# PSUM placement of the second convolution's per-item products, and the PE and Vector hand-off over them

A Trainium2 kernel in raw Bass, reviewed for correctness before it was run.

## The reference

~~~python
import numpy as np
import jax
import jax.numpy as jnp
def _softmax(x, axis=-1):
    return jax.nn.softmax(x, axis=axis)
def _gelu(x):
    return jax.nn.gelu(x, approximate=True)
def _silu(x):
    return jax.nn.silu(x)
def _sigmoid(x):
    return jax.nn.sigmoid(x)
def _layernorm(x, axis=-1, eps=1e-05):
    m = jnp.mean(x, axis=axis, keepdims=True)
    v = jnp.var(x, axis=axis, keepdims=True)
    return (x - m) / jnp.sqrt(v + eps)
def _scatter_add(tgt, idx, src, axis=0):
    return tgt.at[idx].add(src)
def _segment_sum(src, seg, n):
    return jax.ops.segment_sum(src, seg, n)
kernel_name = 'mk_gnn_ffn_d2_gnn_r8_d787f3'
def setup_inputs(seed: int=0):
    np.random.seed(seed)
    _w = jnp.asarray
    def _rec_inputs():
        import jax
        import jax.numpy as jnp
        _gk = jax.random.key(seed)
        x = -0.0003713 + 1 * jax.random.normal(jax.random.fold_in(_gk, 1), (6250, 256), jnp.float32)
        _s = jax.random.randint(jax.random.fold_in(_gk, 2), (50000,), 0, 6250, jnp.int32)
        _d = jax.random.randint(jax.random.fold_in(_gk, 3), (50000,), 0, 6250, jnp.int32)
        _loop = jnp.arange(6250, dtype=jnp.int32)
        src = jnp.concatenate([_s, _d, _loop])
        dst = jnp.concatenate([_d, _s, _loop])
        _o = jnp.argsort(dst, stable=True)
        src = src[_o]
        dst = dst[_o]
        edge_weight = -7.32377e-05 + 0.176746 * jax.random.normal(jax.random.fold_in(_gk, 12), (106250,), jnp.float32)
        return (x, src, dst, edge_weight)
    x, src, dst, edge_weight = _rec_inputs()
    def _L0_gnn_setup():
        import jax, jax.numpy as jnp
        import numpy as np
        N_NODES = 6250
        NNZ = 200000
        D_FEAT = 256
        key = jax.random.key(seed)
        k_x, k_v, k_r, k_c = jax.random.split(key, 4)
        x = jax.random.normal(k_x, (N_NODES, D_FEAT), dtype=jnp.float32)
        std = 1.0 / np.sqrt(NNZ / N_NODES)
        values = jax.random.normal(k_v, (NNZ,), dtype=jnp.float32) * std
        row = jax.random.randint(k_r, (NNZ,), 0, N_NODES, dtype=jnp.int64)
        col = jax.random.randint(k_c, (NNZ,), 0, N_NODES, dtype=jnp.int64)
        return {'x': x, 'values': values, 'row': row, 'col': col}
    _L0_gnn_all = _L0_gnn_setup()
    _L0_gnn_in = {k: v for k, v in _L0_gnn_all.items() if k in ()}
    del _L0_gnn_all
    def _L0_ffn_setup():
        import jax, jax.numpy as jnp
        import numpy as np
        TOP_K = 2
        LN_EPS = 1e-05
        key = jax.random.key(seed)
        ks = jax.random.split(key, 8)
        B, S, D, E, H = (16, 1024, 256, 8, 1024)
        x = jax.random.normal(ks[0], (B, S, D), dtype=jnp.float32)
        Wr = jax.random.normal(ks[1], (D, E), dtype=jnp.float32) * 0.1
        br = jnp.zeros((E,), dtype=jnp.float32)
        ln_g = jnp.ones((E, D), dtype=jnp.float32)
        ln_b = jnp.zeros((E, D), dtype=jnp.float32)
        W1 = jax.random.normal(ks[2], (E, D, H), dtype=jnp.float32) * (1.0 / np.sqrt(D))
        b1 = jnp.zeros((E, H), dtype=jnp.float32)
        W2 = jax.random.normal(ks[3], (E, H, D), dtype=jnp.float32) * (1.0 / np.sqrt(H))
        b2 = jnp.zeros((E, D), dtype=jnp.float32)
        return {'x': x, 'Wr': Wr, 'br': br, 'ln_g': ln_g, 'ln_b': ln_b, 'W1': W1, 'b1': b1, 'W2': W2, 'b2': b2}
    _L0_ffn_all = _L0_ffn_setup()
    _L0_ffn_in = {k: v for k, v in _L0_ffn_all.items() if k in ('Wr', 'br', 'ln_g', 'ln_b', 'W1', 'b1', 'W2', 'b2')}
    del _L0_ffn_all
    def _L1_gnn_setup():
        import jax, jax.numpy as jnp
        import numpy as np
        N = 6250
        E = 200000
        D = 256
        H = 256
        EPS = 1e-05
        def _gcn_conv(x, src, dst, W, b):
            ones = jnp.ones((src.shape[0],), x.dtype)
            deg_out = jnp.maximum(jax.ops.segment_sum(ones, src, num_segments=N), 1.0)
            deg_in = jnp.maximum(jax.ops.segment_sum(ones, dst, num_segments=N), 1.0)
            h = x * (deg_out ** (-0.5))[:, None]
            h = h @ W
            m = jax.ops.segment_sum(h[src], dst, num_segments=N)
            return m * (deg_in ** (-0.5))[:, None] + b
        def _layer_norm(h, gamma, beta):
            mu = jnp.mean(h, axis=-1, keepdims=True)
            var = jnp.mean(jnp.square(h - mu), axis=-1, keepdims=True)
            return (h - mu) * jax.lax.rsqrt(var + EPS) * gamma + beta
        key = jax.random.key(seed)
        ks = jax.random.split(key, 9)
        x = jax.random.normal(ks[0], (N, D), jnp.float32)
        src = jax.random.randint(ks[1], (E,), 0, N)
        dst = jax.random.randint(ks[2], (E,), 0, N)
        W1 = jax.random.normal(ks[3], (D, H), jnp.float32) / np.sqrt(D).astype(np.float32)
        b1 = jnp.zeros((H,), jnp.float32)
        W2 = jax.random.normal(ks[4], (H, H), jnp.float32) / np.sqrt(H).astype(np.float32)
        b2 = jnp.zeros((H,), jnp.float32)
        gamma = jnp.ones((H,), jnp.float32)
        beta = jnp.zeros((H,), jnp.float32)
        return {'x': x, 'W1': W1, 'b1': b1, 'W2': W2, 'b2': b2, 'gamma': gamma, 'beta': beta, 'src': src, 'dst': dst}
    _L1_gnn_all = _L1_gnn_setup()
    _L1_gnn_in = {k: v for k, v in _L1_gnn_all.items() if k in ('W1', 'b1', 'W2', 'b2', 'gamma', 'beta')}
    del _L1_gnn_all
    def _L1_ffn_setup():
        import jax, jax.numpy as jnp
        import numpy as np
        B, S, D = (8, 512, 256)
        H = 4 * D
        CAPACITY = 0.5
        key = jax.random.key(seed)
        ks = jax.random.split(key, 6)
        x = jax.random.normal(ks[0], (B, S, D), dtype=jnp.float32)
        attention_mask = jnp.zeros((B, 1, 1, S), dtype=jnp.float32)
        wr = jax.random.normal(ks[1], (D, 1), dtype=jnp.float32) * 0.02
        br = jnp.zeros((1,), dtype=jnp.float32)
        w1 = jax.random.normal(ks[2], (D, H), dtype=jnp.float32) * 0.02
        b1 = jnp.zeros((H,), dtype=jnp.float32)
        w2 = jax.random.normal(ks[3], (H, D), dtype=jnp.float32) * 0.02
        b2 = jnp.zeros((D,), dtype=jnp.float32)
        return {'x': x, 'attention_mask': attention_mask, 'wr': wr, 'br': br, 'w1': w1, 'b1': b1, 'w2': w2, 'b2': b2}
    _L1_ffn_all = _L1_ffn_setup()
    _L1_ffn_in = {k: v for k, v in _L1_ffn_all.items() if k in ('attention_mask', 'wr', 'br', 'w1', 'b1', 'w2', 'b2')}
    del _L1_ffn_all
    return {'x': x, 'src': src, 'dst': dst, 'edge_weight': edge_weight, 'L0_ffn_Wr': _L0_ffn_in['Wr'], 'L0_ffn_br': _L0_ffn_in['br'], 'L0_ffn_ln_g': _L0_ffn_in['ln_g'], 'L0_ffn_ln_b': _L0_ffn_in['ln_b'], 'L0_ffn_W1': _L0_ffn_in['W1'], 'L0_ffn_b1': _L0_ffn_in['b1'], 'L0_ffn_W2': _L0_ffn_in['W2'], 'L0_ffn_b2': _L0_ffn_in['b2'], 'L1_gnn_W1': _L1_gnn_in['W1'], 'L1_gnn_b1': _L1_gnn_in['b1'], 'L1_gnn_W2': _L1_gnn_in['W2'], 'L1_gnn_b2': _L1_gnn_in['b2'], 'L1_gnn_gamma': _L1_gnn_in['gamma'], 'L1_gnn_beta': _L1_gnn_in['beta'], 'L1_ffn_attention_mask': _L1_ffn_in['attention_mask'], 'L1_ffn_wr': _L1_ffn_in['wr'], 'L1_ffn_br': _L1_ffn_in['br'], 'L1_ffn_w1': _L1_ffn_in['w1'], 'L1_ffn_b1': _L1_ffn_in['b1'], 'L1_ffn_w2': _L1_ffn_in['w2'], 'L1_ffn_b2': _L1_ffn_in['b2']}
def reference(x, src, dst, edge_weight, L0_ffn_Wr, L0_ffn_br, L0_ffn_ln_g, L0_ffn_ln_b, L0_ffn_W1, L0_ffn_b1, L0_ffn_W2, L0_ffn_b2, L1_gnn_W1, L1_gnn_b1, L1_gnn_W2, L1_gnn_b2, L1_gnn_gamma, L1_gnn_beta, L1_ffn_attention_mask, L1_ffn_wr, L1_ffn_br, L1_ffn_w1, L1_ffn_b1, L1_ffn_w2, L1_ffn_b2):
    import jax
    import jax.numpy as jnp
    def _L0_gnn_ref(x, values, row, col):
        import jax, jax.numpy as jnp
        import numpy as np
        N_NODES = 6250
        NNZ = 200000
        D_FEAT = 256
        msgs = values[:, None] * x[col]
        out = jax.ops.segment_sum(msgs, row, num_segments=N_NODES)
        return out
    def _L0_ffn_ref(x, Wr, br, ln_g, ln_b, W1, b1, W2, b2):
        import jax, jax.numpy as jnp
        import numpy as np
        TOP_K = 2
        LN_EPS = 1e-05
        B, S, D = x.shape
        N = B * S
        xt = x.reshape(N, D)
        logits = xt @ Wr + br
        probs = jax.nn.softmax(logits, axis=-1)
        top_p, top_idx = jax.lax.top_k(probs, TOP_K)
        weights = top_p / top_p.sum(axis=-1, keepdims=True)
        mu = xt.mean(axis=-1, keepdims=True)
        var = ((xt - mu) ** 2).mean(axis=-1, keepdims=True)
        xn = (xt - mu) * jax.lax.rsqrt(var + LN_EPS)
        xe = xn[None, :, :] * ln_g[:, None, :] + ln_b[:, None, :]
        h = jax.nn.gelu(jnp.einsum('end,edh->enh', xe, W1) + b1[:, None, :], approximate=False)
        y = jnp.einsum('enh,ehd->end', h, W2) + b2[:, None, :]
        y_tok = jnp.transpose(y, (1, 0, 2))
        sel = jnp.take_along_axis(y_tok, top_idx[:, :, None], axis=1)
        out = (weights[:, :, None] * sel).sum(axis=1)
        return out.reshape(B, S, D)
    def _L1_gnn_ref(x, W1, b1, W2, b2, gamma, beta, src, dst):
        import jax, jax.numpy as jnp
        import numpy as np
        N = 6250
        E = 200000
        D = 256
        H = 256
        EPS = 1e-05
        def _gcn_conv(x, src, dst, W, b):
            ones = jnp.ones((src.shape[0],), x.dtype)
            deg_out = jnp.maximum(jax.ops.segment_sum(ones, src, num_segments=N), 1.0)
            deg_in = jnp.maximum(jax.ops.segment_sum(ones, dst, num_segments=N), 1.0)
            h = x * (deg_out ** (-0.5))[:, None]
            h = h @ W
            m = jax.ops.segment_sum(h[src], dst, num_segments=N)
            return m * (deg_in ** (-0.5))[:, None] + b
        def _layer_norm(h, gamma, beta):
            mu = jnp.mean(h, axis=-1, keepdims=True)
            var = jnp.mean(jnp.square(h - mu), axis=-1, keepdims=True)
            return (h - mu) * jax.lax.rsqrt(var + EPS) * gamma + beta
        h = _gcn_conv(x, src, dst, W1, b1)
        h = jax.nn.relu(h)
        h = _gcn_conv(h, src, dst, W2, b2)
        h = _layer_norm(h, gamma, beta)
        return h
    def _L1_ffn_ref(x, attention_mask, wr, br, w1, b1, w2, b2):
        import jax, jax.numpy as jnp
        import numpy as np
        B, S, D = (8, 512, 256)
        H = 4 * D
        CAPACITY = 0.5
        b, s, d = x.shape
        weights = (jnp.einsum('bsd,do->bso', x, wr) + br)[..., 0]
        k = max(1, int(CAPACITY * s))
        kk = k - 1 if k > 1 else 1
        _, idx = jax.lax.top_k(weights, k)
        sel_idx = idx[:, :kk]
        sel = jnp.take_along_axis(x, sel_idx[:, :, None], axis=1)
        h = jax.nn.gelu(jnp.einsum('bkd,dh->bkh', sel, w1) + b1)
        y = jnp.einsum('bkh,hd->bkd', h, w2) + b2
        w_sel = jnp.take_along_axis(weights, sel_idx, axis=1)
        y = y * w_sel[..., None]
        batch_idx = jnp.arange(b)[:, None]
        processed = jnp.zeros_like(x).at[batch_idx, sel_idx].set(y)
        return processed + x
    x = x + _L0_gnn_ref(_layernorm(x, axis=-1), edge_weight, src, dst)
    x = x + _L0_ffn_ref(_layernorm(x, axis=-1)[None], L0_ffn_Wr, L0_ffn_br, L0_ffn_ln_g, L0_ffn_ln_b, L0_ffn_W1, L0_ffn_b1, L0_ffn_W2, L0_ffn_b2)[0]
    x = x + _L1_gnn_ref(_layernorm(x, axis=-1), L1_gnn_W1, L1_gnn_b1, L1_gnn_W2, L1_gnn_b2, L1_gnn_gamma, L1_gnn_beta, src, dst)
    x = x + _L1_ffn_ref(_layernorm(x, axis=-1)[None], L1_ffn_attention_mask, L1_ffn_wr, L1_ffn_br, L1_ffn_w1, L1_ffn_b1, L1_ffn_w2, L1_ffn_b2)[0]
    return x
_drawn_inputs = setup_inputs
def setup_inputs(seed=0):
    import zlib
    import numpy as np
    out = dict(_drawn_inputs(seed))
    spreads = {'L0_ffn_br': (0.0, 0.1),
     'L0_ffn_ln_g': (1.0, 0.2),
     'L0_ffn_ln_b': (0.0, 0.1),
     'L0_ffn_b1': (0.0, 0.1),
     'L0_ffn_b2': (0.0, 0.1),
     'L1_gnn_b1': (0.0, 0.1),
     'L1_gnn_b2': (0.0, 0.1),
     'L1_gnn_gamma': (1.0, 0.2),
     'L1_gnn_beta': (0.0, 0.1),
     'L1_ffn_b1': (0.0, 0.8),
     'L1_ffn_b2': (0.0, 0.8)}
    factors = {'L1_ffn_wr': 4.29, 'L1_ffn_w1': 8.0, 'L1_ffn_w2': 8.0}
    for name, (base, spread) in spreads.items():
        noise = np.random.default_rng([zlib.crc32(name.encode()), seed]).standard_normal(out[name].shape)
        drawn = base * np.exp(spread * noise) if base else spread * noise
        out[name] = jnp.asarray(drawn.astype(out[name].dtype))
    for name, factor in factors.items():
        out[name] = (out[name] * factor).astype(out[name].dtype)
    return out
~~~

## The kernel before

This version passed the check below.

Parts that the change does not touch are left out, as marked.

~~~python
import itertools
from contextlib import ExitStack
import concourse.bass as bass
from concourse import mybir
P = 128
ALU = mybir.AluOpType
ACT = mybir.ActivationFunctionType
F32 = mybir.dt.float32
BF16 = mybir.dt.bfloat16
I32 = mybir.dt.int32
I16 = mybir.dt.int16
AX = mybir.AxisListType
FAR = 1.0e6
EPS = 1.0e-5
IN_RANGE = "computed on the chip from counts, within its range for any input"
class Chain:
    def __init__(self, engine, sem):
        self.engine, self.sem, self.n, self.loop, self.k = engine, sem, 0, None, 0
    def __call__(self, instruction):
        instruction.then_inc(self.sem, 1)
        if self.loop is None:
            self.n += 1
# ... lines 23 to 34 left out
def gnn_program(nc, x, src, dst, edge_weight, Wr, br, ln_g, ln_b, W1, b1, W2, b2,
                gW1, gb1, gW2, gb2, gamma, beta, fwr, fbr, fw1, fb1, fw2, fb2, out):
    N, D = x.shape
    E = src.shape[0]
    NE, H = W1.shape[0], W1.shape[2]
    T = -(-N // P)
    LAST = N - (T - 1) * P
    KC = D // P
    HC = H // P
    NBLK = -(-E // P)
    TAIL = E - (NBLK - 1) * P
    U = 16
    UM = UC = 24
    U2 = 20
    NI = -(-(NBLK + T - 1) // U) * U
    ROUNDS = NI // U
    assert U == 16
    NIT = -(-NI // P)
    NIP = NIT * P
# ... lines 54 to 56 left out
    W = D + 2
    EC = 7 * P
    EP = -(-E // EC)
    FULL, PART = E // EC, E % EC
    assert 96 < FULL < EP < P and PART > 0
    CUTS = [40, 80]
    ENDS_AT = [c * EC for c in CUTS] + [E]
    COUNT = [EC * c for c in CUTS] + [EC * EP]
    NBS = [CUTS[0] * 7, (CUTS[1] - CUTS[0]) * 7, NBLK - CUTS[1] * 7]
    BASES = [0, (NBS[0] + 1) * P, (NBS[0] + NBS[1] + 2) * P]
    LENGTHS = [ENDS_AT[0], ENDS_AT[1] - ENDS_AT[0], E - ENDS_AT[1]]
    MSGS = BASES[2] + (NBS[2] + 1) * P
    FIRST = [NBS[0], NBS[0] + NBS[1]]
    MIX = [(f // 8, -(-(f + T - 1) // 8)) for f in FIRST]
    assert all(f % 8 == 0 and 8 * (b - a) <= 56 for f, (a, b) in zip(FIRST, MIX)) and MIX[0][1] < MIX[1][0]
    QUADS = [-(-(n + 2 * T - 1) // 4) for n in NBS]
    NQ = sum(QUADS)
    NPR = 2 * NQ
    GROUPS = [-(-2 * q // P) for q in QUADS]
    CH = 7
    NCH = T // CH
    assert CH * NCH == T
    PP = 2 * P
    NT = 2 * ((2 * N - NE) // PP + NE)
    KSEL = max(1, N // 2) - 1
    PAIRS_ = -(-T // 2)
    FPAD = T * P + 2 * P
    with ExitStack() as ctx:
        def sb(name, shape, dt=F32):
            return ctx.enter_context(nc.sbuf_tensor(name, shape, dt))
        def sem(name):
            return ctx.enter_context(nc.semaphore(name))
        def dram(name, shape, dt=F32):
            return nc.dram_tensor(name, shape, dt).ap()
# ... lines 91 to 98 left out
        WORK = 6700
        SMALL = 2496
# ... lines 101 to 105 left out
        IOTA = sb("iota", [P, P])
        IDENT = sb("ident", [P, P])
        ONES = sb("ones", [P, P])
        TRI = sb("tri", [P, P])
        TRIB = sb("trib", [P, 3, P], BF16)
        PT = sb("param_t", [P, P])
        WRS = sb("wrs", [P, KC, NE])
        B2B = sb("b2_rows", [P, NE * D])
        BRB = sb("brb", [P, NE + 1])
# ... lines 115 to 118 left out
        XACC = XACCf.rearrange("p (t d) -> p t d", d=D + 1)
        X = XACC[:, :, 0:D]
        W1B = [reg_a[:, k * KC * H:(k + 1) * KC * H].rearrange("p (c h) -> p c h", c=KC) for k in range(2)]
        XNf = reg_b[:, 0:T * D]
        XN = XNf.rearrange("p (t d) -> p t d", d=D)
        ACCf = reg_b[:, 0:T * (D + 1)]
        ACC = ACCf.rearrange("p (t d) -> p t d", d=D + 1)
# ... lines 126 to 129 left out
        DG = ta[:, 0:NIP].rearrange("p (k n) -> p k n", n=P)
        RF = ta[:, NIP:NIP + NIT * 2 * P].rearrange("p (k a j) -> p k a j", k=NIT, a=2)
        CD = work[:, 0:NIP]
        DREL = tables[:, 0:NIP]
        WT = tables[:, NIP:2 * NIP]
        SRCI = tables[:, 2 * NIP:3 * NIP].bitcast(I32)
        SB = tables[:, 3 * NIP:4 * NIP]
        OUT_OF = tables[:, 4 * NIP:5 * NIP]
        WRW = tables[:, 4 * NIP:4 * NIP + KC * P].rearrange("p (c n) -> p c n", c=KC)
        CSP = tables[:, 5 * NIP:5 * NIP + NPR]
        RELQ = tables[:, 5 * NIP + NPR:5 * NIP + NPR + 32]
# ... lines 141 to 148 left out
        ROW_D, ROW_SA, ROW_SB = rows[0:1, 0:NIP], rows[0:1, NIP:NIP + NPR], rows[0:1, NIP + NPR:NIP + 2 * NPR]
        ROW_C, ROW_N, ROW_L = (rows[0:1, a_:a_ + n_] for a_, n_ in
                               ((NIP + 2 * NPR, NI), (NIP + 2 * NPR + NI, NI // 4), (NIP + 2 * NPR + NI + NI // 4, NB4)))
        at = NIP + 2 * NPR + NI + NI // 4 + NB4
        ROW_R, ROW_P = rows[0:1, NIP:2 * NIP], rows[0:1, at:at + T]
        ROW_I = rows[0:1, at + T:at + 2 * T]
        ROW_CB = B2B[0:1, 0:NI].bitcast(I16)
        CB4 = ROW_CB.rearrange("p (g a j) -> p g a j", a=2, j=4)
        ROW_E, TILEI = B2B[0:1, NI:NI + NI // 8].bitcast(I16), B2B[0:1, NI + NI // 8:2 * NI + NI // 8].bitcast(I32)
# ... lines 158 to 166 left out
        DSTR, SRCR, DSTF, HIB, CMPD, CMPS, PADM, PADR, MASKS, PICK, FIXS = carve(0, EC + 2, EC, EC + 2, EC, EC // 2, EC // 2, W,
                                                                           3 * P, 3 * (EC // 2), 52, 104)
        DSTR, SRCR, PADR = DSTR.bitcast(I32), SRCR.bitcast(I32), PADR.bitcast(I32)
        HID, HIS = (a_.bitcast(BF16) for a_ in (HIB[:, 0:EC // 2], HIB[:, EC // 2:EC]))
        CMPD, CMPS = CMPD.bitcast(BF16), CMPS.bitcast(BF16)
        MASKS = [CMPD] + [MASKS[:, k * (EC // 2):(k + 1) * (EC // 2)].bitcast(BF16) for k in range(3)]
        PICK = PICK.bitcast(BF16)
        CMPS2 = DSTR.bitcast(BF16)[:, 0:EC]
        OHR = 20
        OHP = ta[:, 0:OHR * P].rearrange("p (s n) -> p s n", n=P)
        DIST = ta[:, OHR * P:(OHR + 8) * P].rearrange("p (s n) -> p s n", n=P)
        assert T * (D + 1) + (OHR + 8) * P <= NE * KC * H and OHR % 4 == 0 and NI % 4 == 0
        G, BOH8 = carve(0, UM * W, 2 * 246)
        G = G.rearrange("p (u w) -> p u w", w=W)
        GCf = work[:, 0:UC * (D + 1)]
        GC = GCf.rearrange("p (u w) -> p u w", w=D + 1)
        GC2 = work[:, 0:U2 * D].rearrange("p (u w) -> p u w", w=D)
        assert U2 * D >= 9 * T * NE + 4 * T and U2 * D + 4 * D <= WORK
        XT2 = work[:, U2 * D:U2 * D + 2 * D]
        XE2 = work[:, U2 * D + 2 * D:U2 * D + 4 * D].rearrange("p (c n) -> p c n", c=KC)
        HT2 = B2B[:, 0:HC * PP].rearrange("p (c n) -> p c n", c=HC)
        BOHP = [BOH8[:, k * 246:(k + 1) * 246].bitcast(BF16)[:, 0:10 * T].rearrange("p (j t) -> p j t", t=T) for k in range(2)]
        BOH8 = [b_[:, 1:10, :] for b_ in BOHP]
        OHT = ta[:, 0:8 * P].rearrange("p (s n) -> p s n", n=P)
        ROWB = ta[:, 8 * P:16 * P].bitcast(BF16).rearrange("p (k n) -> p k n", k=2)
        RANKS = ta[:, 16 * P:16 * P + 8 * T].rearrange("p (j t) -> p j t", t=T)
        RD = ta[:, 24 * P:24 * P + NIT * P // 2].bitcast(BF16).rearrange("p (k j) -> p k j", j=P)
        MIXT = tables[:, 5 * NIP + NPR + 32:5 * NIP + NPR + 32 + 8 * T].rearrange("p (j t) -> p j t", t=T)
        at = 5 * NIP + NPR + 32 + 8 * T
        PAIRS = tables[:, at:at + 246].bitcast(BF16)[:, 0:10 * T].rearrange("p (j t) -> p j t", t=T)
        FOURS = [tables[:, at + 246 + k * 196:at + 246 + (k + 1) * 196].bitcast(BF16).rearrange("p (j t) -> p j t", t=T)
# ... lines 198 to 200 left out
        QW = 4 * W
        CMPB = reg_b[:, T * D + 3 * P:T * D + 3 * P + NIT * NB4].rearrange("p (k g) -> p k g", g=NB4)
        ENDS = reg_b[:, T * D + 3 * P + NIT * NB4:T * D + 3 * P + (NIT + 1) * NB4]
        at = T * D + 3 * P + (NIT + 1) * NB4
        BLKF, BLKT = reg_b[0:1, at:at + NIP], reg_b[0:1, at + NIP:at + 2 * NIP].bitcast(I32)
        assert at + 2 * NIP <= NE * HC * D
        SOHS = ta[:, 16 * P + 8 * T:24 * P + 8 * T].rearrange("p (k s n) -> p k s n", k=2, n=P)
        SOHA = work[:, 0:8 * P].rearrange("p (k s n) -> p k s n", k=2, n=P)
        DISTA = work[:, 8 * P:16 * P].rearrange("p (k s n) -> p k s n", k=2, n=P)
        SROW = ta[:, 8 * P:8 * P + NIT * P].bitcast(I32).rearrange("p (k j) -> p k j", j=P)
        SROWF = ta[:, 0:NIT * P].rearrange("p (k j) -> p k j", j=P)
        BSRC = tables[:, 3 * NIP:4 * NIP].bitcast(I32)
        DGQ = reg_b[:, T * D:T * D + 3 * P].rearrange("p (k n) -> p k n", n=P)
        QG = [reg_b[:, T * D + k * QW:T * D + (k + 1) * QW] for k in range(3)] + [B2B[:, 0:QW]]
        QG += [work[:, 16 * P + k * QW:16 * P + (k + 1) * QW] for k in range(4)]
        assert 16 * P + 4 * QW <= WORK
        QG = [q_.rearrange("p (b w) -> p b w", w=W) for q_ in QG]
        assert T * D + 3 * QW <= NE * HC * D and QW <= NE * D
        XR, XT, ZB = carve(0, 2 * CH * D, 2 * D, 2 * D)
        XR = XR.rearrange("p (s t d) -> p s t d", s=2, d=D)
        XT = XT.rearrange("p (s c n) -> p s c n", s=2, c=KC)
        ZB = ZB.rearrange("p (s d) -> p s d", s=2)
        TE = T * NE
        LG, PR, EQ, OHB, TOT, INC, TI = carve(0, TE, TE, TE, 2 * TE, 2 * TE, 2 * TE, 4 * T)
        A_OH = work[:, 0:8 * P]
        at = 9 * TE + 4 * T
        B_OH, C_OH = work[:, at:at + 16 * NT], work[:, at + 16 * NT:at + 24 * NT]
        assert 8 * P <= 3 * TE and at + 24 * NT <= WORK
        C_OH = C_OH.rearrange("p (s n) -> p s n", s=8)
        A_OH = A_OH.rearrange("p (s n) -> p s n", s=8)
        B_OH = B_OH.rearrange("p (s n) -> p s n", s=8)
        IDT = INC[:, TE:TE + T]
        GT = INC[:, TE + T:TE + 3 * T].rearrange("p (s t) -> p s t", s=2)
        PR3, EQ3, LG3 = (a_.rearrange("p (t e) -> p t e", e=NE) for a_ in (PR, EQ, LG))
        OH1, OH2 = (OHB[:, k * TE:(k + 1) * TE].rearrange("p (t e) -> p t e", e=NE) for k in range(2))
        EXC, PA = TOT[:, 0:TE], TOT[:, TE:2 * TE].rearrange("p (t e) -> p t e", e=NE)
        HILO = TI[:, 0:4 * T].rearrange("p (h s t) -> p h s t", h=2, s=2)
        TII = EQ[:, 0:4 * T].bitcast(I32).rearrange("p (h s t) -> p h s t", h=2, s=2)
        HTB, GX, XE, YO, HS = carve(0, HC * PP, 2 * D, KC * PP, 4 * D, D)
        HT = [h_.rearrange("p (c n) -> p c n", c=HC) for h_ in (HTB, tables[:, 4096:4096 + HC * PP])]
        GX = GX.rearrange("p (h d) -> p h d", h=2)
        XE = XE.rearrange("p (c n) -> p c n", c=KC)
        YO = YO.rearrange("p (b h d) -> p b h d", b=2, h=2)
# ... lines 244 to 249 left out
        FBR = BRB[:, NE:NE + 1]
# ... lines 251 to 256 left out
        BOH = sm(26).bitcast(BF16)
        PIDX = sm(32).bitcast(I32)
        POS, JUNK = sm(8), sm(64)
        CNT = sm(104)
        START1, START2, BASE, DELTA1 = (sm(T + 1) for _ in range(4))
        TAIL_AT = 24 * P + NIT * P // 2
        START3, DELTA2 = (ta[:, TAIL_AT + k * (T + 1):TAIL_AT + (k + 1) * (T + 1)] for k in range(2))
        at = TAIL_AT + 2 * (T + 1)
        SEL = [ta[:, at + 56 * k:at + 56 * k + 8 * (MIX[k][1] - MIX[k][0])] for k in range(2)]
        STARTS, DELTA = [START1, START2, START3], [DELTA1, DELTA2]
        assert 24 * P + 8 * T <= TAIL_AT and at + 112 <= NE * KC * H - T * (D + 1)
        J14 = sm(NIT)
        ZERO = sm(2 * NT)
        MV = sm(4 * T).rearrange("p (s t k) -> p s t k", s=2, k=2)
        MV6 = sm(2 * 6 * CH).rearrange("p (s t k) -> p s t k", s=2, k=6)
        SQ, RS, NB = (sm(2 * T).rearrange("p (s t) -> p s t", s=2) for _ in range(3))
# ... lines 273 to 275 left out
        SGN = sm(T - 1)
        J7 = sm(NIT)
        ST, STI, BLF, ENF, NB49, INCL, OFF, KK, DK, TJ = (sm(T + 1) for _ in range(10))
        BSEL, KSL, ATB, ATK, ATC = (sm(NIT) for _ in range(5))
        BLKI = sm(NIT).bitcast(I32)
        STI = STI.bitcast(I32)
        VAL = sm(T)
        WV = sm(T)
        HITS = EQ[:, 0:7 * T].rearrange("p (k t) -> p k t", t=T)
        RM, PK = sm(T), sm(2 * T).rearrange("p (s t) -> p s t", s=2)
        DESC, TOFF, TLN, PB = (sm(NE) for _ in range(4))
        TILER, LESS, PERM = START2[:, 0:T], ENF[:, 0:T], sm(T)
        NBT, BLS, KEY, BLKS = DO, DI, T1, KSL.bitcast(I32)
        COL3, TILEC, ATT = sm(4), sm(1), sm(NIT)
        TLI = sm(NE).bitcast(I32)
        SC = sm(24)
        CNTS = sm(7)
        BITS, SOME = CNT[:, 0:77].bitcast(I32).rearrange("p (r k) -> p r k", k=7), START1[:, 0:T]
        MINUS_G, MINUS_F = sm(1), sm(1)
        EDGE = sm(3).bitcast(I32)
        EF, EI = sm(5), sm(3).bitcast(I32)
        DISORDER = sm(1).bitcast(I32)
        assert taken[0] <= SMALL, taken[0]
        BANKS = 8
        banks = ctx.enter_context(nc.psum_tensor("banks", [P, BANKS * 512], F32))
        ps = [banks[:, k * 512:(k + 1) * 512] for k in range(BANKS)]
        sems = {}
        def z(name):
            if name not in sems:
                sems[name] = ctx.enter_context(nc.semaphore(name))
# ... lines 306 to 314 left out
        POOL_ = mybir.EngineType.Pool
        PE_, DVE_, SP_, ACT_ = (mybir.EngineType.PE, mybir.EngineType.DVE, mybir.EngineType.SP,
                                mybir.EngineType.Activation)
        block = ctx.enter_context(nc.Block())
        NORMS = dict(ln0=("a", 0), ln1=("a", 1), ln3=("a", 2))
# ... lines 320 to 330 left out
        B_ACT = 5
        LN_A, LN_B = 3, 5
        CONST = 8
        ROW_AT = (2, 3, 4, 5, 10, 11, 12, 17, 18, 19, 24, 25, 26, 28)
        SUM_AT = [b + 4 for a, b in MIX]
        RATE = [6, 6]
        def quads_by(n):
            return sum(min(QUADS[k], max(0, n + 1 - SUM_AT[k]) * RATE[k] // 2) for k in range(2))
        EARLY = quads_by(NB8 - 1)
# ... lines 340 to 345 left out
            late = q - EARLY
            return q % 4 if late < 0 or late % 8 >= 4 else 4 + late % 8
        def landings(q):
            same = [k for k in range(q + 1) if landing(k) == landing(q)]
            return z(f"sorted_in{landing(q)}"), 32 * len(same)
        def landing_user(q):
            return max([k for k in range(q) if landing(k) == landing(q)], default=None)
        def relative(q, n=4):
            return RELQ[:, q % 8 * 4:q % 8 * 4 + n]
        def by_act(q):
            return q > EARLY + 1 and q % 2 == 1
        def hots(q):
            a, k = hots_slot(q)
            return (SOHA if a else SOHS)[:, k]
        def hots_made(q):
            n = sum(1 for k in range(q + 1) if by_act(k) == by_act(q))
            return z("s_oh_act" if by_act(q) else "s_oh"), n
        def hots_user(q):
            return max([k for k in range(q) if hots_slot(k) == hots_slot(q)], default=None)
        def hots_slot(q):
            return (by_act(q), q // 2 % 2 if q > EARLY + 1 else q % 2)
        def sum_bank(pr):
            return 5 + pr % 3 if pr < 2 * EARLY else pr % 8
        def bank_user(pr):
            return max([k for k in range(max(0, pr - 16), pr) if sum_bank(k) == sum_bank(pr)], default=None)
        PAR_IN = 7 * 16
        MOE_STEPS = NT // 2
        SEARCH = [(28, 3), (25, 3), (22, 3), (19, 3), (16, 3), (13, 3), (10, 3), (7, 3), (4, 3), (1, 3), (0, 1)]
        MOE = dict(tag="moe", tiles=NT, tiles_before=0, bias=4 * NE, gelu=ACT.Gelu, table=xn2_t, target=x2_t)
        assert (T - 1) * NE + P <= 512 and KC * P <= NIP
        TILES_BEFORE = dict(rt=0, c1=T, c2=2 * T)
        AHEAD = 3
        assert AHEAD < UC // 4
        def gathered(tag, g):
            each = [16 * min(4, NBLK - 4 * k) for k in range(NB4)]
            return sum(each[g % (UC // 4):g + 1:UC // 4])
        for_tiles = [(2 * j, min(2, T - 2 * j)) for j in range(PAIRS_)]
        READY = [NI if 2 * j + 2 > T - 1 else (2 * j + 2) * (NBLK + T - 1) // (T - 1) for j in range(PAIRS_)]
        assert T % 2 == 1 and NBLK + T - 1 <= NI
        LAST_J = PAIRS_ - 1
        DIT = GW1.rearrange("p c d -> p (c d)")[0:T, 0:P]
        def due(after, i):
            return [j for j in range(PAIRS_) if READY[j] + after + 10 * (j == LAST_J) == i]
        AT_TR, AT_MM, AT_SUM, AT_STD5, AT_SCALE5, AT_NORM5, AT_ADD, AT_STD4, AT_SCALE4, AT_NORM4 = 4, 10, 13, 16, 18, 21, 24, 28, 30, 33
        AT_FTR, AT_XE, AT_F1, AT_GELU, AT_F2, AT_Y = 38, 41, (44, 48, 52, 56), (46, 50, 54, 58), (61, 62, 63, 64), 67
        TAIL_J = next(j for j in range(PAIRS_) if READY[j] + AT_FTR > NI + 1)
        END = READY[LAST_J] + AT_NORM4 + 11
        def bank_f(j):
            return (6, 6) if j < LAST_J else (5, 4)
        def bank_u(j, k0):
            return ps[3 if j >= TAIL_J and k0 // 2 % 2 else 7]
        def message_half(i):
            return ps[i % 6 // 2][:, i % 2 * D:(i % 2 + 1) * D]
        def in_rank(i):
            return RC2[:, i // P, 0, i % P:i % P + 1]
        def source_rank(i):
            return RC2I[:, i // P, 1, i % P:i % P + 1]
        def gathered2(g):
            first = sum(16 * min(4, NBLK - 4 * k) for k in range(NB4) if k % (UC // 4) == g % (U2 // 4))
            return z(f"conv_in{g % (U2 // 4)}"), first + 64 * (g // (U2 // 4) + 1)
        def expert(engine, j):
            return nc.values_load_multi_w_load_instructions(
                etab[0:1, bass.ds(j, 1)], engines=[engine], min_val=0, max_val=NE - 1,
                skip_runtime_bounds_check_because=IN_RANGE)[1][0]
        def per_node(a_, n=NE):
            return a_.rearrange("p (t o) -> p t o", o=1).to_broadcast([P, a_.shape[1], n])
        def per_column(a_, n):
            return a_.rearrange("p (o d) -> p o d", o=1).to_broadcast([P, n, a_.shape[1]])
        def landed(eng, n):
            for u in range(0, UM, 4):
                eng.wait_ge(z(f"ring_dma{u // 4}"), 64 * ((n - u + UM - 1) // UM))
        def quad_loads(eng, which, q0, n):
            v = table_offsets(which, ROW_SB[:, 2 * q0:2 * (q0 + n)], BASES[2] // P + NBS[2] - 1)
            for q in range(q0, q0 + n):
                user = landing_user(q)
                if user is not None:
                    eng.wait_ge(z("s_mm"), 4 * (user + 1))
                for k in range(2):
                    eng.dma_start(QG[landing(q)][:, 2 * k:2 * k + 2, :],
                                  msgs[bass.ds(v[2 * (q - q0) + k] * P, 2 * P), :].rearrange("(p s) w -> p s w", s=2)
                                  ).then_inc(landings(q)[0], 16)
        @block.sync
        def _(sp):
            for to, a in ((SRCR, src), (DSTR, dst)):
                sp.dma_start(to[0:96, 0:EC], a[0:96 * EC].rearrange("(p j) -> p j", p=96)).then_inc(z("edges_in"), 16)
            sp.wait_ge(z("pads_set"), 1)
            for to, a in ((SRCR, src), (DSTR, dst)):
                sp.dma_start(to[96:FULL, 0:EC], a[96 * EC:FULL * EC].rearrange("(p j) -> p j", p=FULL - 96)
                             ).then_inc(z("edges_in"), 16)
                sp.dma_start(to[FULL:EP, 0:PART], a[FULL * EC:E].rearrange("(p j) -> p j", p=1)).then_inc(z("edges_in"), 16)
            sp.dma_start(DSTR[0:FULL - 1, EC:EC + 1],
                         dst[EC:FULL * EC].rearrange("(p j) -> p j", p=FULL - 1)[:, 0:1],
                         allow_slow_non_contiguous=True).then_inc(z("edges_in"), 16)
            sp.dma_start(DSTR[FULL - 1:FULL, EC:EC + 1], dst[FULL * EC:FULL * EC + 1].rearrange("(p j) -> p j", p=1)
                         ).then_inc(z("edges_in"), 16)
            for c in range(NCH):
                n = CH - (c == NCH - 1)
                sp.dma_start(X[:, c * CH:c * CH + n, :], nodes(x, c, n)).then_inc(z(f"x_in{c}"), 16)
            sp.dma_start(X[0:LAST, T - 1, :], x[(T - 1) * P:N, :]).then_inc(z(f"x_in{NCH - 1}"), 16)
            full = (NBLK - 1) * P
            for a, arr in enumerate((dst, src, edge_weight.bitcast(I32))):
                sp.dma_start(rec[0:NBLK - 1, a, :], arr[0:full].rearrange("(b j) -> b j", j=P)).then_inc(z("rec_in"), 16)
                sp.dma_start(rec[NBLK - 1:NBLK, a, 0:TAIL],
                             arr[full:E].rearrange("(b j) -> b j", b=1)).then_inc(z("rec_in"), 16)
                sp.dma_start(rec[NBLK - 1:NBLK, a, TAIL:P],
                             PADR[0:1, a * P:a * P + P - TAIL]).then_inc(z("rec_in"), 16)
            for k in range(2):
# ... lines 453 to 560 left out
        def _(pool):
# ... lines 562 to 643 left out
            def gathers_by_rank(table):
                for i in range(NI):
                    u = i % U2
                    if i >= U2 and i % 4 == 0:
                        pool.wait_ge(z("p2_mm"), i - U2 + 4)
                    g.indirect_dma_start(GC2[:, u, :], None, table,
                                         bass.IndirectOffsetOnAxis(ap=source_rank(i), axis=0)
                                         ).then_inc(z(f"conv_in{u // 4}"), 16)
# ... lines 652 to 677 left out
        def _(act):
# ... lines 679 to 777 left out
            def target_hots(tag):
# ... lines 779 to 786 left out
                for i in range(0, NI, 4):
                    if i + 4 < NI:
                        distances(i + 4)
                    act.wait_ge(z("conv_dist"), i + 4)
                    if i >= OHR:
                        act.wait_ge(z(f"{tag}_mm"), i - OHR + 4)
                    a.activation(OHP[:, i % OHR:i % OHR + 4, :], DIST[:, i % 8:i % 8 + 4, :], ACT.Relu, scale=-1.0,
                                 bias=ONES[:, 0:1]).then_inc(z("conv_oh"), 4)
            target_hots("p1")
# ... lines 796 to 854 left out
            for i in range(0, END + 16, 4):
                if i + 4 < NI:
                    distances2(i + 4)
                if i < NI:
                    act.wait_ge(z("conv_dist"), NI + i + 4)
                    if i >= OHR:
                        act.wait_ge(z("p2_mm"), i - OHR + 4)
                    a.activation(OHP[:, i % OHR:i % OHR + 4, :], DIST[:, i % 8:i % 8 + 4, :], ACT.Relu, scale=-1.0,
                                 bias=ONES[:, 0:1]).then_inc(z("conv_oh"), 4)
                for p_ in range(i - 15, i - 11):
# ... lines 865 to 890 left out
        def _(v):
# ... lines 892 to 1116 left out
            HI = DG.rearrange("p k n -> p (k n)").bitcast(I32)
# ... lines 1118 to 1271 left out
            def s_add(pr):
                v.wait_ge(z("s_mm"), 2 * pr + 2)
                if pr:
                    v.wait_ge(z("s_add"), pr)
                acc = XACCf[:, bass.ds(offs[pr], D + 1)]
                v.tensor_tensor(acc, acc, ps[sum_bank(pr)][:, 0:D + 1], ALU.add).then_inc(z("s_add"), 1)
            def s_quad(q, end):
                if q % 2 == 0 or run_start(q):
# ... lines 1280 to 1568 left out
                step(ins)
                stats2(j, 0, lambda t: ACC[:, t, 0:D], "a")
            def stats2(j, s_, of, which):
                r, n = for_tiles[j]
                for h in range(n):
                    ins = v.bn_stats(MV6[:, s_, h, :], of(r + h))
                step(ins)
                for h in range(n):
                    ins = v.bn_aggr(MV[:, s_, r + h, :], MV6[:, s_, h, :])
                ins.then_inc(z(f"norm_var_{which}"), 1)
            def scale2(j, s_, which, before, plus_one=None):
                r, n = for_tiles[j]
                w_ = slice(r, r + n)
                rs = RS[:, s_, w_]
                v.wait_ge(z(f"norm_var_{which}"), before + j + 1)
                v.wait_ge(z(f"norm_std_{which}"), before + j + 1)
                step(v.reciprocal(rs, SQ[:, s_, w_]))
                newton(rs, T1[:, 0:n], MV[:, s_, w_, 1], EPS)
                if plus_one is not None:
                    v.tensor_scalar(plus_one[:, w_], rs, 1.0, None, ALU.add)
                v.scalar_tensor_tensor(NB[:, s_, w_], MV[:, s_, w_, 0], -1.0, rs, ALU.mult, ALU.mult
                                       ).then_inc(z(f"norm_scale_{which}"), 1)
            def residual2(j):
                r, n = for_tiles[j]
                w_ = slice(r, r + n)
                v.wait_ge(z("norm_norm_a"), 3 * NCH + j + 1)
                step(v.tensor_tensor(ACC[:, w_, 0:D], ACC[:, w_, 0:D], per_column(GAMB, n), ALU.mult))
                step(v.tensor_tensor(X[:, w_, :], X[:, w_, :], ACC[:, w_, 0:D], ALU.add))
                stats2(j, 1, lambda t: X[:, t, :], "b")
            def score2(j):
                r, n = for_tiles[j]
                w_ = slice(r, r + n)
                v.wait_ge(z("norm_scale_b"), j + 1)
                step(v.scalar_tensor_tensor(T1[:, 0:n], MV[:, 0, w_, 0], MINUS_G, ACC[:, w_, D], ALU.mult, ALU.add))
                step(v.tensor_tensor(T1[:, 0:n], T1[:, 0:n], RS[:, 0, w_], ALU.mult))
                step(v.tensor_tensor(WV[:, w_], T1[:, 0:n], WV[:, w_], ALU.add))
                step(v.scalar_tensor_tensor(T1[:, 0:n], MV[:, 1, w_, 0], MINUS_F, WV[:, w_], ALU.mult, ALU.add))
                step(v.tensor_tensor(T1[:, 0:n], T1[:, 0:n], RS[:, 1, w_], ALU.mult))
                step(v.tensor_scalar(WV[:, w_], T1[:, 0:n], FBR, None, ALU.add))
            def result2(j):
                r, n = for_tiles[j]
                v.wait_ge(z("net_mm2"), NT + j + 1)
                v.tensor_tensor(ACC[:, r:r + n, 0:D], ps[bank_f(j)[1]][:, 0:n * D].rearrange("p (h d) -> p h d", d=D),
                                per_column(FB2B, n), ALU.add).then_inc(z("net_y"), 1)
            side = itertools.chain(score_parts(), search_parts())
            for i in range(END):
                if i < NI:
                    if i % 4 == 0:
                        offs2 = table_offsets(DVE_, ROW_R[:, i:i + 4], (T - 1) * (D + 1))
                    v.wait_ge(z("p2_mm"), i + 1)
                    if i:
                        v.wait_ge(z("conv_add"), i)
                    acc = ACCf[:, bass.ds(offs2[i % 4], D)]
                    v.tensor_tensor(acc, acc, ps[i % 4][:, 0:D], ALU.add).then_inc(z("conv_add"), 1)
                    if i == 6:
                        v.wait_ge(z("side_tr"), 4)
                        step(v.tensor_copy(DIT, ps[4][0:T, 0:P]))
                        v.engine_nop().then_inc(z("pair_diag"), 1)
                    if i == 14:
                        v.wait_ge(z("side_tr"), 5)
                        step(v.tensor_copy(DI, ps[5][:, 0:T]))
                    if i % 4 == 2:
                        next(side, None)
                if i == NI - 1:
                    v.wait_ge(z("conv_add"), NI)
                for j in due(AT_SUM, i):
                    product2(j)
                for j in due(AT_SCALE5, i):
                    scale2(j, 0, "a", 3 * NCH)
                for j in due(AT_ADD, i):
                    residual2(j)
                for j in due(AT_SCALE4, i):
                    scale2(j, 1, "b", 0, RS1)
                    score2(j)
                for j in due(AT_Y, i):
                    if j < TAIL_J:
                        result2(j)
            assert next(side, "none") == "none"
            ROUND = [0]
            def counted(ins, n=1):
                ins.then_inc(z("cnt_set"), 1)
                ROUND[0] += 1
                v.wait_ge(z("cnt_sum"), ROUND[0])
                return ps[1][:, 0:n]
            def count(scores, bound, op):
                return counted(v.scalar_tensor_tensor(T1, scores, bound, VAL, op, ALU.mult, accum_out=CNTS[:, 0:1]))
            THR, SIGN, KTH, NEED = (SC[:, k:k + 1] for k in range(2, 6))
            CAND, KEEP = SC[:, 6:13], SC[:, 13:20]
            total = count(WV, ZEROC, ALU.is_ge)
            step(v.tensor_scalar(SIGN, total, float(KSEL), None, ALU.is_ge))
            step(v.tensor_scalar(KTH, SIGN, float(2 * KSEL - N - 1), float(N - KSEL + 1), ALU.mult, ALU.add))
            step(v.tensor_scalar(SIGN, SIGN, 2.0, -1.0, ALU.mult, ALU.add))
            step(v.scalar_tensor_tensor(RM, WV, SIGN, VAL, ALU.mult, ALU.mult))
            step(v.tensor_tensor(RM, RM, SOME, ALU.add))
            step(v.memset(THR, 0.0))
            for r, (low, bits) in enumerate(SEARCH):
                n = (1 << bits) - 1
                step(v.tensor_tensor(CAND[:, 0:n].bitcast(I32), BITS[:, r, 0:n], THR.bitcast(I32).to_broadcast([P, n]),
                                     ALU.bitwise_or))
                step(v.tensor_tensor(HITS[:, 0:n, :], per_column(RM, n), in_columns(CAND[:, 0:n], T), ALU.is_ge))
                total = counted(v.tensor_reduce(CNTS[:, 0:n], HITS[:, 0:n, :], AX.X, ALU.add), n)
                step(v.tensor_scalar(KEEP[:, 0:n], total, KTH, 3.0e38, ALU.is_ge, ALU.mult))
                step(v.tensor_tensor(KEEP[:, 0:n], CAND[:, 0:n], KEEP[:, 0:n], ALU.min))
                step(v.tensor_reduce(SC[:, 20:21], KEEP[:, 0:n], AX.X, ALU.max))
                step(v.tensor_tensor(THR, THR, SC[:, 20:21], ALU.max))
            step(v.tensor_scalar(THR, THR, SIGN, None, ALU.mult))
            total = count(WV, THR, ALU.is_gt)
# ... lines 1676 to 1695 left out
        def _(pe):
# ... lines 1697 to 1896 left out
            def item_products(tag):
# ... lines 1898 to 1904 left out
                for i in range(NI):
# ... lines 1906 to 1912 left out
                    at = nc.s_assert_within(offs[4 + i % 4], 0, (BANKS - 1) * 512, skip_runtime_bounds_check_because=IN_RANGE)
                    ins = pe.matmul(banks[:, bass.ds(at, D + 1)], OHP[:, i % OHR, :],
                                    GCf[:, bass.ds(offs[i % 4], D + 1)], start=False, stop=True, skip_group_check=True)
                    if i % 4 == 3:
# ... lines 1917 to 1955 left out
            def turned(j):
                r, n = for_tiles[j]
                pe.wait_ge(z("conv_add"), READY[j])
                if j:
                    pe.wait_ge(z("norm_var_a"), 3 * NCH + j)
# ... lines 1961 to 1988 left out
                if j or k0:
                    pe.wait_ge(z("net_gelu"), (MOE_STEPS + j) * HC + k0 - 2 * (j > TAIL_J or j == TAIL_J and k0 > 0))
                for k in (k0, k0 + 1):
                    for c in range(KC):
                        ins = pe.matmul(bank_u(j, k0)[:, k % 2 * PP:k % 2 * PP + n * P], fw1s[:, c, k * P:(k + 1) * P], XE2[:, c, 0:n * P],
                                        start=(c == 0), stop=(c == KC - 1))
                    ins.then_inc(z("net_mm1"), 1)
            def forward_rows(j, h, k0):
                pe.wait_ge(z("net_gelu"), (MOE_STEPS + j + 1) * HC)
                for k in range(k0, k0 + HC // 2):
                    w_ = fw2a[:, k, :] if k < HC5 else fw2b[:, k - HC5, :]
                    ins = pe.matmul(ps[bank_f(j)[1]][:, h * D:(h + 1) * D], HT2[:, k, h * P:(h + 1) * P], w_,
                                    start=(k == 0), stop=(k == HC - 1))
                if k0 and h == for_tiles[j][1] - 1:
                    ins.then_inc(z("net_mm2"), 1)
            def forward_tail():
                for j in range(TAIL_J, PAIRS_):
                    forward_inputs(j)
                    forward_units(j, 0)
                    yield
                    for k in range(2, HC, 2):
                        forward_units(j, k)
                        yield
                    for h in range(for_tiles[j][1]):
                        forward_rows(j, h, 0)
                        forward_rows(j, h, HC // 2)
                        yield
            pe.wait_ge(z("conv_ready"), 2)
            for i in range(END):
                if i == 4:
                    pe.transpose(ps[4][0:T, 0:P], DI, IDENT[:]).then_inc(z("side_tr"), 1)
                if i == 12:
                    pe.wait_ge(z("pair_diag"), len(ROW_AT) + 2)
                    pe.matmul(ps[5][:, 0:T], DIT, PERM[0:T, :], start=True, stop=True).then_inc(z("side_tr"), 1)
                for j in due(AT_TR, i):
                    turned(j)
                for j in due(AT_MM, i):
                    linear2(j)
                for j in due(AT_FTR, i):
                    if j < TAIL_J:
                        forward_inputs(j)
                for h, at in enumerate(AT_F1):
                    for j in due(at, i):
                        if j < TAIL_J:
                            forward_units(j, 2 * h)
                for h, at in enumerate(AT_F2):
                    for j in due(at, i):
                        if j < TAIL_J:
                            forward_rows(j, h // 2, h % 2 * (HC // 2))
                if i < NI:
                    if i % 4 == 0:
                        pe.wait_ge(*gathered2(i // 4))
                        pe.wait_ge(z("conv_oh"), NI + i + 4)
                    if i >= 4:
                        pe.wait_ge(z("conv_add"), i - 3)
                    pe.matmul(ps[i % 4][:, 0:D], OHP[:, i % OHR, :], GC2[:, i % U2, :], start=True, stop=True
                              ).then_inc(z("p2_mm"), 1)
            left = forward_tail()
            for n, (_, bits) in enumerate([(0, 1)] + SEARCH + [(0, 1)]):
                pe.wait_ge(z("cnt_set"), n + 1)
                w_ = (1 << bits) - 1
                pe.matmul(ps[1][:, 0:w_], ONES[:], CNTS[:, 0:w_], start=True, stop=True).then_inc(z("cnt_sum"), 1)
                next(left, None)
            pe.wait_ge(z("mark_set"), 1)
            pe.matmul(ps[1][0:T, 64:65], EQ[:, 0:T], ONES[:, 0:1], start=True, stop=True).then_inc(z("mark_rank"), 1)
            pe.wait_ge(z("mark_set"), 2)
            pe.matmul(ps[0][:, 0:T], TRI[:], EQ[:, 0:T], start=True, stop=False)
            pe.matmul(ps[0][:, 0:T], ONES[0:T, :], INC[0:T, 0:T], start=False, stop=True).then_inc(z("mark_rank"), 1)
            for _ in left:
                pass
_INS = ['x', 'src', 'dst', 'edge_weight', 'L0_ffn_Wr', 'L0_ffn_br', 'L0_ffn_ln_g', 'L0_ffn_ln_b', 'L0_ffn_W1',
        'L0_ffn_b1', 'L0_ffn_W2', 'L0_ffn_b2', 'L1_gnn_W1', 'L1_gnn_b1', 'L1_gnn_W2', 'L1_gnn_b2', 'L1_gnn_gamma',
        'L1_gnn_beta', 'L1_ffn_wr', 'L1_ffn_br', 'L1_ffn_w1', 'L1_ffn_b1', 'L1_ffn_w2', 'L1_ffn_b2']
def kernel(**inputs):
    import numpy as _np
    import concourse.bacc as _bacc
    from concourse import mybir as _mybir
    from concourse.bass_utils import run_bass_kernel_spmd as _run
    nc = _bacc.Bacc("TRN2", target_bir_lowering=False, num_devices=1)
    arrays, args = {}, []
    for name in _INS:
        a = _np.ascontiguousarray(inputs[name])
        arrays[f"in_{name}_dram"] = a
        args.append(nc.dram_tensor(f"in_{name}_dram", a.shape, _mybir.dt.from_np(a.dtype), kind="ExternalInput").ap())
    shape = inputs["x"].shape
    args.append(nc.dram_tensor("out_0_dram", shape, _mybir.dt.from_np(_np.dtype("float32")),
                               kind="ExternalOutput").ap())
    gnn_program(nc, *args)
    r = _run(nc, [arrays], core_ids=[0])
    return r.results[0]["out_0_dram"]
~~~

## The change

The second convolution pass produces one [128, 256] fp32 product per item, and each product fills only half of a 2 KiB PSUM bank. The change packs two items into each of banks 0 to 3 through a new helper, `item_half`, so eight items can be in flight instead of four. PE's reuse wait is relaxed to match, which lets it run further ahead of the Vector engine's accumulate into `ACC`.

~~~diff
--- before.py
+++ after.py
@@ -395,8 +395,10 @@
         def bank_u(j, k0):
             return ps[3 if j >= TAIL_J and k0 // 2 % 2 else 7]
         def message_half(i):
             return ps[i % 6 // 2][:, i % 2 * D:(i % 2 + 1) * D]
+        def item_half(i):
+            return ps[i % 8 // 2][:, i % 2 * D:(i % 2 + 1) * D]
         def in_rank(i):
             return RC2[:, i // P, 0, i % P:i % P + 1]
         def source_rank(i):
             return RC2I[:, i // P, 1, i % P:i % P + 1]
@@ -1618,9 +1620,9 @@
                     v.wait_ge(z("p2_mm"), i + 1)
                     if i:
                         v.wait_ge(z("conv_add"), i)
                     acc = ACCf[:, bass.ds(offs2[i % 4], D)]
-                    v.tensor_tensor(acc, acc, ps[i % 4][:, 0:D], ALU.add).then_inc(z("conv_add"), 1)
+                    v.tensor_tensor(acc, acc, item_half(i), ALU.add).then_inc(z("conv_add"), 1)
                     if i == 6:
                         v.wait_ge(z("side_tr"), 4)
                         step(v.tensor_copy(DIT, ps[4][0:T, 0:P]))
                         v.engine_nop().then_inc(z("pair_diag"), 1)
@@ -2038,11 +2040,11 @@
                 if i < NI:
                     if i % 4 == 0:
                         pe.wait_ge(*gathered2(i // 4))
                         pe.wait_ge(z("conv_oh"), NI + i + 4)
-                    if i >= 4:
-                        pe.wait_ge(z("conv_add"), i - 3)
-                    pe.matmul(ps[i % 4][:, 0:D], OHP[:, i % OHR, :], GC2[:, i % U2, :], start=True, stop=True
+                    if i >= 8:
+                        pe.wait_ge(z("conv_add"), i - 7)
+                    pe.matmul(item_half(i), OHP[:, i % OHR, :], GC2[:, i % U2, :], start=True, stop=True
                               ).then_inc(z("p2_mm"), 1)
             left = forward_tail()
             for n, (_, bits) in enumerate([(0, 1)] + SEARCH + [(0, 1)]):
                 pe.wait_ge(z("cnt_set"), n + 1)
~~~

## The check

The check is the build for the chip, then a run in the instruction-level simulator with its race detector on. The run must end, and the outputs must be finite and agree with the reference within bounds. The ways it can end:

A. it passes
B. a data race: two accesses to the same memory (SBUF, PSUM or DRAM) that nothing orders, a PSUM bank conflict among them
C. a semaphore race: a wait that different increments can meet, or an increment or clear that is not ordered with a wait and can change what the wait sees
D. deadlock or hang: instructions wait on each other for ever, whether the build finds the cycle, the simulator stops, or the run times out
E. NaN or inf turns up in an output or on the way
F. wrong values: finite, but they differ from the reference by more than the check allows
G. a read of memory that was never written or still holds another tile's data, or an access out of bounds
H. the build refuses the kernel: no space, an operand or instruction that the hardware rules do not allow, or a check of the builder such as low-precision accumulation
I. the chip stops the program with an error

## The review, before the run

**Slot map.** `item_half(i)` is `ps[i % 8 // 2][:, i % 2 * D:(i % 2 + 1) * D]`, with D = 256. Items 0 and 1 take columns 0:256 and 256:512 of bank 0, items 2 and 3 take bank 1, and items 6 and 7 take bank 3. No slice crosses a bank. PE and Vector use the same helper, so shapes and indices agree.

**Reuse of one half.** Item i overwrites item i-8. PE waits `conv_add >= i - 7`. Vector increments `conv_add` once per item, so that count means items 0 to i-8 have been added. For i = 8 the wait is 1, so item 0 is done. By bytes this is exact, with no off-by-one.

**Sharing of a bank.** This is the doubtful place. Previously items i and i+1 were in different banks, and `i % 4` returned to a bank only after `conv_add >= i - 3`, when its only reader had finished. Now a bank has two tenants.

- Odd item, i = 1: PE issues matmul 0 into bank 0, columns 0:256, and increments `p2_mm` to 1. It then issues matmul 1 into bank 0, columns 256:512, with no `conv_add` wait because i < 8. Vector passes `v.wait_ge(z("p2_mm"), 1)` and reads bank 0, columns 0:256. Nothing orders that read against matmul 1.
- Odd item in steady state, i = 9: PE waits `conv_add >= 2`, but the neighbour in bank 0 is item 8. Ordering its read first would need `conv_add >= 9`.
- Even item, i = 8: PE waits `conv_add >= 1` and writes bank 0. Item 1 sits in the other half and its add needs `conv_add >= 2`, so Vector may still be reading it.

The gather and one-hot waits fall only at `i % 4 == 0`, so they never separate an even item from the odd one after it. Every matmul writes all 128 partitions, so the two accesses meet in all four quadrants.

The Trainium skill's PSUM page says that a TensorE write and a VectorE read of one bank and quadrant collide even on disjoint columns. The chip raises an error instead of stalling, so ordering must be by bank. This is raw code with hand-written semaphores, so nothing inserts the missing edge.

**Surrounding code.** The visible code mostly orders by bank. `bank_u` alternates banks 3 and 7 in the tail, and `forward_units` waits for earlier gelus before refilling a bank. `forward_rows` fills both halves and increments `net_mm2` only after the last. `message_half` also packs halves, but its waits are not shown. If its reader drains tile by tile beside PE writes, the checker must tolerate the pattern. That is the main argument for a pass.

**Checked and found safe.**
- Written bits: each item is a single `start=True, stop=True` matmul. Clearing the bank's bits leaves the neighbour's data intact, and nothing accumulates later.
- Tail banks: `ps[3]` in `bank_u` and `ps[1]` in the counts are used after the loop. `turned(LAST_J)` waits `conv_add >= NI` by then.
- - Side work: the visible side products use banks 4 and 5, with `bank_f` and `bank_u` on 6 and 7 during the loop. The new upper halves of 0 to 3 have no visible competitor there.
- First trip: upper halves may hold earlier products. `conv_ready` and the gather of the finished table come before item 0, as they did for the lower halves.
- SBUF rings: `OHP` and `GC2` have 20 slots each, released by `p2_mm`, and are unaffected.
- Deadlock: the new wait is weaker than the old one. At i = 12 PE needs `pair_diag` from Vector's i = 6, which needs `p2_mm` 7 and `side_tr` 4, the latter raised at PE's i = 4. No cycle appears.
- Semaphores: `conv_add` and `p2_mm` keep one incrementing engine each in this loop and stay monotonic.
- Numerics: the same products are added in the same order.

**Least trust:** the PE wait `conv_add, i - 7` paired with `item_half(i)`. It protects one half, while the resource that needs protecting is the bank.

Chances: A 0.19, B 0.74, C 0.01, D 0.01, E 0.01, F 0.02, G 0.01, H 0.005, I 0.005.

Forecast: B.

## The result

The version failed with a data race.

~~~text
PsumBankConflict: PSUM bank conflict (core 0): DVE READ(banks) and the earlier PE WRITE(banks) both use PSUM bank 0, partitions 0-31, and nothing orders them: the earlier instruction is PE instruction #5900 and engine DVE is only synchronized with PE instructions through #5899. Two engines may not access one 2048-byte PSUM bank within the same 32-partition quadrant at the same time, reads included and whether or not their bytes overlap (here partitions 0-127 on PE and 0-127 on DVE): the bank is one single-ported RAM per partition and the hardware does not arbitrate. On trn2 the NEFF runs to completion and NRT reports TRAINIUM_NC_ERROR_TYPE_PSUM_COLLISION (NRT_EXEC_COMPLETED_WITH_ERR, code 1004), a colliding read can return corrupted data and a colliding Activation or DVE write is mostly dropped; measured for every pairing of a PE write, an Activation read or write and a DVE read or write in one block, clean across quadrants and across banks. Order the two with a semaphore wait, or put them on different banks. (neuron-cc's scheduler fences such pairs, in a pass concourse does not run; Tile serializes the accesses to each PSUM bank.)
Prior Instruction I-88666 :  PE Matmult out=[dt.float32@banks_set+256:[[4096, 128], [1, 256]]] in=[dt.float32@work_set+256:[[6700, 128], [1, 256]], dt.float32@reg_a_set+12721:[[16384, 128], [1, 128]]] start_tensor_calc=True stop_tensor_calc=True tile_size=(128, 128) tile_position=(0, 0)  update:S[p2_mm]++1
Current Instruction I-45638 : DVE TensorTensor out=[dt.float32@reg_b_set:R[DVE_tmp_45641][[16384, 128], [1, 256]]] in=[dt.float32@reg_b_set:R[DVE_tmp_45641][[16384, 128], [1, 256]], dt.float32@banks_set:[[4096, 128], [1, 256]]] op=AluOpType.add  update:S[conv_add]++1
~~~

## The repair

A later version passed the same check. Against the failing version:

~~~diff
--- before.py
+++ after.py
@@ -1611,19 +1611,20 @@
                 r, n = for_tiles[j]
                 v.wait_ge(z("net_mm2"), NT + j + 1)
                 v.tensor_tensor(ACC[:, r:r + n, 0:D], ps[bank_f(j)[1]][:, 0:n * D].rearrange("p (h d) -> p h d", d=D),
                                 per_column(FB2B, n), ALU.add).then_inc(z("net_y"), 1)
             side = itertools.chain(score_parts(), search_parts())
             for i in range(END):
                 if i < NI:
                     if i % 4 == 0:
                         offs2 = table_offsets(DVE_, ROW_R[:, i:i + 4], (T - 1) * (D + 1))
-                    v.wait_ge(z("p2_mm"), i + 1)
+                    if i % 2 == 0:
+                        v.wait_ge(z("p2_mm"), i + 2)
                     if i:
                         v.wait_ge(z("conv_add"), i)
                     acc = ACCf[:, bass.ds(offs2[i % 4], D)]
                     v.tensor_tensor(acc, acc, item_half(i), ALU.add).then_inc(z("conv_add"), 1)
                     if i == 6:
                         v.wait_ge(z("side_tr"), 4)
                         step(v.tensor_copy(DIT, ps[4][0:T, 0:P]))
                         v.engine_nop().then_inc(z("pair_diag"), 1)
                     if i == 14:
@@ -2035,22 +2036,23 @@
                             forward_units(j, 2 * h)
                 for h, at in enumerate(AT_F2):
                     for j in due(at, i):
                         if j < TAIL_J:
                             forward_rows(j, h // 2, h % 2 * (HC // 2))
                 if i < NI:
                     if i % 4 == 0:
                         pe.wait_ge(*gathered2(i // 4))
                         pe.wait_ge(z("conv_oh"), NI + i + 4)
-                    if i >= 8:
-                        pe.wait_ge(z("conv_add"), i - 7)
-                    pe.matmul(item_half(i), OHP[:, i % OHR, :], GC2[:, i % U2, :], start=True, stop=True
-                              ).then_inc(z("p2_mm"), 1)
+                    if i >= 8 and i % 2 == 0:
+                        pe.wait_ge(z("conv_add"), i - 6)
+                    ins = pe.matmul(item_half(i), OHP[:, i % OHR, :], GC2[:, i % U2, :], start=True, stop=True)
+                    if i % 2 == 1:
+                        ins.then_inc(z("p2_mm"), 2)
             left = forward_tail()
             for n, (_, bits) in enumerate([(0, 1)] + SEARCH + [(0, 1)]):
                 pe.wait_ge(z("cnt_set"), n + 1)
                 w_ = (1 << bits) - 1
                 pe.matmul(ps[1][:, 0:w_], ONES[:], CNTS[:, 0:w_], start=True, stop=True).then_inc(z("cnt_sum"), 1)
                 next(left, None)
             pe.wait_ge(z("mark_set"), 1)
             pe.matmul(ps[1][0:T, 64:65], EQ[:, 0:T], ONES[:, 0:1], start=True, stop=True).then_inc(z("mark_rank"), 1)
             pe.wait_ge(z("mark_set"), 2)
~~~

## Which parts matter

Each of these was run through the same check:

- only the part of the repair at lines 1620 to 1620 (from `v.wait_ge(z("p2_mm"), i + 1)`) of the failing version: failed with a data race ("PsumBankConflict: PSUM bank conflict (core 0): PE WRITE(banks) and the earlier DVE READ(banks) both use PSUM bank 0, partitions 0-31, and nothing orders them: the earlier instruction is DVE instruction #3890 and engine PE is only synchronized with DVE instructions through #3889. Two engines may not access one 2048-byte PSUM bank within the same 32-partition quadrant at the same time, reads included and whether or not their bytes overlap (here partitions 0-127 on DVE and 0-127 on PE): the bank is one single-ported RAM per partition and the hardware does n")
- only the part of the repair at lines 2044 to 2047 (from `if i >= 8:`) of the failing version: passed the check

## Why

**The fault.** `item_half(i)`, `ps[i % 8 // 2][:, i % 2 * D:(i % 2 + 1) * D]`, puts items i and i+1 (i even) in the two halves of one bank. The waits around it still protect one half each.

Vector starts the add of an even item after `v.wait_ge(z("p2_mm"), i + 1)`. That count is met by the even item's own matmul. PE then issues the odd item's matmul into the same bank, and no wait makes it follow the add or makes the add follow it.

**Reading the message.** The PE write goes to `banks_set+256`, the upper half of bank 0, so i % 8 = 1. Its moving operand is `work_set+256`. `GC2` starts at `work` column 0 with 256 columns per slot, so this is slot 1 and i % 20 = 1. Together these give i = 1, or 1 plus a multiple of 40. The first such trip is i = 1, where the PE wait is skipped because i < 8.

The Vector read is `banks_set`, columns 0:256 of bank 0, the lower half. Vector is synchronized "through #5899" and the conflicting write is #5900. This fits a wait that covers the even matmul and stops one short of its neighbour. The bytes are disjoint, but all 128 partitions of the bank are shared.

**A second gap.** PE reuses a bank after `pe.wait_ge(z("conv_add"), i - 7)`. For i = 8 the wait is 1, so only the add of item 0 is known to be done. The add of item 1 may still be reading the upper half of bank 0. With only the Vector line repaired, the check failed this way: a PE write against an earlier Vector read on bank 0, with PE synchronized through #3889 and the read at #3890. That text carries no offsets, but adds 0 and 1 are neighbours in Vector's code and fit it.

**What the repair does.** The PE part alone passed, so it is sufficient for the check. It makes two edits.

- `if i >= 8 and i % 2 == 0:` with `pe.wait_ge(z("conv_add"), i - 6)` lets PE enter a bank only after both earlier tenants, items i-8 and i-7, have been added. For i = 8 the wait is 2.
- `if i % 2 == 1:` with `ins.then_inc(z("p2_mm"), 2)` publishes a pair only when its second matmul completes. `p2_mm` then takes even values only. The old Vector wait for i + 1, odd for an even item, can be met only by i + 2. Both writes into the bank are therefore ordered before either read.

These are real orderings by bank, so they cure the fault and do not merely silence the check. Totals are unchanged because NI is a multiple of 16. The other visible waits on `p2_mm`, `i - U2 + 4` and `i - OHR + 4`, have multiples of 4 as thresholds and are met at the same matmul as before.

The Vector edit, `if i % 2 == 0:` with `i + 2`, is not needed once the PE part is in. It states the pair threshold openly and drops a wait on odd items.

**Not settled.** The two edits inside the PE part were not run separately. Single increments kept, with the Vector edit and the `i - 6` wait, would by the same counting also order the banks (not run).

## On a chip

It can do harm on a chip. The Trainium skill's PSUM page reports that a TensorE write overlapping a VectorE read of the same bank and quadrant, disjoint columns included, raises `PSUM_COLLISION` (status 1004), and that colliding reads mostly get wrong data. No chip run is shown, so whether these two instructions would overlap in time in this kernel is not settled.

## The review in hindsight

The review was right. The deciding step was the trace of items 0 and 1: PE "then issues matmul 1 into bank 0, columns 256:512, with no `conv_add` wait because i < 8", while Vector passes its wait for `p2_mm` 1. The offsets in the message match that trace. Its even-item case, i = 8 against the add of item 1, fits the second conflict, which the run with only the Vector line repaired brought out.

One real flaw is in the closing line. Of the waits, it names only "the PE wait `conv_add, i - 7`", paired with `item_half(i)`, as the place of least trust. That wait does not run for i < 8, so raising its threshold alone could not have ordered the pair of items 0 and 1. The other half of the fault was the point at which `p2_mm` released Vector, `v.wait_ge(z("p2_mm"), i + 1)`. The review used that wait in its trace, as `v.wait_ge(z("p2_mm"), 1)`, but left it out of its conclusion.

## What to carry to other kernels

When a change packs two results into one PSUM bank on the same partitions, redo both directions of the hand-off per bank: each read by another engine must be ordered against every write into the bank, the neighbour's included, and each write against every such read. Here that meant a reader that waits for the last write into the bank, and a next writer that waits for the last read of it. A wait that is exact for the bytes of one half can still leave the neighbouring half's access unordered, and disjoint columns do not help. Check the first trips too, where reuse waits may be skipped and the producer's count may be all that orders the pair. Publishing the count once per bank, on its last write, can repair the reader's side without touching the reader.
